# Raw-Bass kernel for the pairwise bilinear interaction: PE matmuls with bias in PSUM, products split between VectorE and GpSimd, double-buffered tiles

A Trainium2 kernel in raw Bass, reviewed for correctness before it was run.

## The reference

~~~python
import numpy as np
import jax
import jax.numpy as jnp
def _softmax(x, axis=-1):
    return jax.nn.softmax(x, axis=axis)
def _gelu(x):
    return jax.nn.gelu(x, approximate=True)
def _silu(x):
    return jax.nn.silu(x)
def _sigmoid(x):
    return jax.nn.sigmoid(x)
def _layernorm(x, axis=-1, eps=1e-05):
    m = jnp.mean(x, axis=axis, keepdims=True)
    v = jnp.var(x, axis=axis, keepdims=True)
    return (x - m) / jnp.sqrt(v + eps)
def _scatter_add(tgt, idx, src, axis=0):
    return tgt.at[idx].add(src)
def _segment_sum(src, seg, n):
    return jax.ops.segment_sum(src, seg, n)
kernel_name = 'mk_rec_standalone_d1_rec_r8_047562'
def setup_inputs(seed: int=0):
    np.random.seed(seed)
    _w = jnp.asarray
    def _rec_inputs():
        import jax
        import jax.numpy as jnp
        _rk = jax.random.key(seed)
        r_x = -0.000521161 + 1.00038 * jax.random.normal(jax.random.fold_in(_rk, 1), (2048, 26, 32), jnp.float32)
        return r_x
    r_x = _rec_inputs()
    def _L0_rec_setup():
        import jax, jax.numpy as jnp
        import numpy as np
        FIELD_SIZE = 26
        EMBED_DIM = 32
        _I, _J = np.triu_indices(FIELD_SIZE, k=1)
        NUM_PAIRS = _I.shape[0]
        key = jax.random.key(seed)
        k1, k2, k3 = jax.random.split(key, 3)
        B = 512
        x = jax.random.normal(k1, (B, FIELD_SIZE, EMBED_DIM), dtype=jnp.float32)
        W = jax.random.normal(k2, (NUM_PAIRS, EMBED_DIM, EMBED_DIM), dtype=jnp.float32) * (1.0 / np.sqrt(EMBED_DIM))
        b = jax.random.normal(k3, (NUM_PAIRS, EMBED_DIM), dtype=jnp.float32) * 0.01
        return {'x': x, 'W': W, 'b': b}
    _L0_rec_all = _L0_rec_setup()
    _L0_rec_in = {k: v for k, v in _L0_rec_all.items() if k in ('W', 'b')}
    del _L0_rec_all
    return {'r_x': r_x, 'L0_rec_W': _L0_rec_in['W'], 'L0_rec_b': _L0_rec_in['b']}
def reference(r_x, L0_rec_W, L0_rec_b):
    import jax
    import jax.numpy as jnp
    def _L0_rec_ref(x, W, b):
        import jax, jax.numpy as jnp
        import numpy as np
        FIELD_SIZE = 26
        EMBED_DIM = 32
        _I, _J = np.triu_indices(FIELD_SIZE, k=1)
        NUM_PAIRS = _I.shape[0]
        i_idx = jnp.asarray(_I)
        j_idx = jnp.asarray(_J)
        v_i = x[:, i_idx, :]
        v_j = x[:, j_idx, :]
        t = jnp.einsum('bpd,ped->bpe', v_i, W) + b[None, :, :]
        return t * v_j
    y = _L0_rec_ref(r_x, L0_rec_W, L0_rec_b)
    return y
_drawn_inputs = setup_inputs
def setup_inputs(seed=0):
    import zlib
    import numpy as np
    out = dict(_drawn_inputs(seed))
    spreads = {}
    factors = {'L0_rec_b': 5.587}
    for name, (base, spread) in spreads.items():
        noise = np.random.default_rng([zlib.crc32(name.encode()), seed]).standard_normal(out[name].shape)
        drawn = base * np.exp(spread * noise) if base else spread * noise
        out[name] = jnp.asarray(drawn.astype(out[name].dtype))
    for name, factor in factors.items():
        out[name] = (out[name] * factor).astype(out[name].dtype)
    return out
~~~

## The kernel

A first version; none has passed the check yet.

The kernel computes, for every pair (i, j) of 26 fields, the projection of field i by that pair's 32×32 weight plus a bias, multiplied by field j. It takes the batch in 16 tiles of 128 rows. Each x tile is transposed on the PE, and all pairs of one field form one wide fp32 matmul on a 32-row strip, with the bias added by a K=3 matmul over three bf16 parts. VectorE multiplies most units straight out of PSUM, while ScalarE and GpSimd share the rest. Loads, transposes, compute and stores overlap through counted semaphores.

~~~python
import concourse.bass as bass
from concourse import mybir
from contextlib import ExitStack
def pairwise_bilinear_kernel(nc: bass.Bass, x: bass.AP, W: bass.AP, b: bass.AP, out: bass.AP):
    fp32 = mybir.dt.float32
    bf16 = mybir.dt.bfloat16
    ALU = mybir.AluOpType
    ACT = mybir.ActivationFunctionType
    P = 128
    BATCH, F, D = x.shape
    PAIRS = F * (F - 1) // 2
    TILES = BATCH // P
    COLS = PAIRS * D
    ROWG = P // D
    XG = (F + ROWG - 1) // ROWG
    BANK = 512
    SLOTS = 4
    def npairs(i):
        return F - 1 - i
    first_pair = [sum(npairs(k) for k in range(i)) for i in range(F)]
    w_first = [sum(npairs(k) for k in range(i % ROWG, i, ROWG)) for i in range(F)]
    W_BLOCKS = max(w_first[i] + npairs(i) for i in range(F))
    VEC, GPS, TRN = "v", "g", "t"
    UNITS = [((i,), GPS if i in (3, 7, 11, 15) else VEC) for i in range(18)]
    UNITS.insert(12, ((), TRN))
    UNITS += [((18, 22), GPS), ((19, 23), VEC), ((20,), VEC), ((21,), VEC), ((24,), VEC)]
    assert len(UNITS) % SLOTS == 0
    NU = len(UNITS)
    vec_upto = [sum(o == VEC for _, o in UNITS[:u + 1]) for u in range(NU)]
    gps_upto = [sum(o == GPS for _, o in UNITS[:u + 1]) for u in range(NU)]
    mm_upto = [sum(o != TRN for _, o in UNITS[:u + 1]) for u in range(NU)]
    NV, NG, NM = vec_upto[-1], gps_upto[-1], mm_upto[-1]
    TU = UNITS.index(((), TRN))
    GC = 2
    CHUNKS = [(0, 4), (4, 8), (8, 14), (14, F - 1)]
    NC = len(CHUNKS)
    chunk_of = {i: c for c, (lo, hi) in enumerate(CHUNKS) for i in range(lo, hi)}
    def last_unit(c):
        return max(u for u, (fields, _) in enumerate(UNITS) if any(chunk_of[i] == c for i in fields))
    x_rows = x.rearrange("(t p) f d -> t p (f d)", p=P)
    out_rows = out.rearrange("(t p) c e -> t p (c e)", p=P)
    BR = 104
    assert COLS % BR == 0
    BC = COLS // BR
    b_flat = b.rearrange("c e -> (c e)")
    parts_dram = nc.dram_tensor("bias_parts", [3, COLS], bf16, kind="Internal").ap()
    ctx = ExitStack()
    with ctx:
        def sb(name, shape, dt):
            return ctx.enter_context(nc.sbuf_tensor(name, shape, dt))
        def sem(name):
            return ctx.enter_context(nc.semaphore(name))
        x_sb = [sb(f"x_sb{h}", [P, F * D], fp32) for h in range(2)]
        xT = [sb(f"xT{h}", [P, XG * P], fp32) for h in range(2)]
        out_sb = [sb(f"out_sb{h}", [P, COLS], fp32) for h in range(2)]
        t_sb = [sb(f"t_sb{n}", [P, 2 * BANK], fp32) for n in range(2)]
        W_sb = sb("W_sb", [P, W_BLOCKS * D], fp32)
        bias_rows = sb("bias_rows", [P, COLS], bf16)
        ones = sb("ones", [P, P], bf16)
        ident = sb("ident", [P, P], fp32)
        b_sb = sb("b_sb", [BR, BC], fp32)
        b_rest = sb("b_rest", [BR, BC], fp32)
        b_parts = sb("b_parts", [BR, 3, BC], bf16)
        slot = [ctx.enter_context(nc.psum_tensor(f"slot{s}", [P, 2 * BANK], fp32)) for s in range(SLOTS)]
        x_in = [sem(f"x_in{h}") for h in range(2)]
        w_in = [sem(f"w_in{g}") for g in range(XG)]
        b_in = sem("b_in")
        b_split = sem("b_split")
        parts_out = sem("parts_out")
        bias_in = sem("bias_in")
        ones_set = sem("ones_set")
        ident_set = sem("ident_set")
        x_turned = sem("x_turned")
        xT_ready = sem("xT_ready")
        mm_done = sem("mm_done")
        vec_done = sem("vec_done")
        act_done = sem("act_done")
        gps_done = sem("gps_done")
        stored = [[sem(f"stored{h}_{c}") for c in range(NC)] for h in range(2)]
        block = ctx.enter_context(nc.Block())
        def over_tiles(eng, tile_steps):
            with eng.Fori(0, TILES // 2 - 1) as k:
                for h in range(2):
                    tile_steps(k * 2 + h, k, h, True)
            for h in range(2):
                tile_steps(TILES - 2 + h, TILES // 2 - 1, h, h == 0)
        @block.sync
        def _(sp):
            sp.dma_start(b_sb[:, :], b_flat.rearrange("(r c) -> r c", r=BR)).then_inc(b_in, 16)
            for h in range(2):
                sp.dma_start(x_sb[h][:, :], x_rows[h, :, :]).then_inc(x_in[h], 16)
            sp.wait_ge(b_split, 4)
            sp.dma_start(parts_dram.rearrange("k (r c) -> r k c", r=BR), b_parts[:, :, :]).then_inc(parts_out, 16)
            sp.wait_ge(parts_out, 16)
            for q in range(ROWG):
                sp.dma_start(bias_rows[D * q:D * q + 3, :], parts_dram[:, :]).then_inc(bias_in, 16)
            def store(k, h):
                t = 2 * k + h
                ends = [last_unit(c) for c in range(NC)]
                steps = [(t * P * COLS + first_pair[lo] * D, (t + 1) * NV + vec_upto[u], t * NG + GC + gps_upto[u])
                         for (lo, _), u in zip(CHUNKS, ends)]
                if not isinstance(k, int):
                    steps = [tuple(sp.snap(v) for v in step) for step in steps]
                for c, (lo, hi) in enumerate(CHUNKS):
                    a, z = first_pair[lo] * D, first_pair[hi] * D
                    at, vec, gps = steps[c]
                    sp.wait_ge(vec_done, vec)
                    sp.wait_ge(gps_done, gps)
                    sp.dma_start(bass.AP(out.tensor, at, [[COLS, P], [1, z - a]]),
                                 out_sb[h][:, a:z]).then_inc(stored[h][c], 16)
            def next_load(t, h):
                sp.dma_start(x_sb[h][:, :], x_rows[t + 2, :, :]).then_inc(x_in[h], 16)
            with sp.Fori(0, TILES // 2 - 1) as k:
                for h in range(2):
                    store(k, h)
                    next_load(k * 2 + h, h)
            for h in range(2):
                store(TILES // 2 - 1, h)
            for h in range(2):
                for c in range(NC):
                    sp.wait_ge(stored[h][c], 16 * (TILES // 2))
        @block.gpsimd
        def _(pool):
            nc.gpsimd.memset(ident[:, :], 0.0).then_inc(ident_set, 1)
            pool.wait_ge(ident_set, 1)
            nc.gpsimd.affine_select(out=ident[:, :], in_=ident[:, :], compare_op=ALU.not_equal, fill=1.0,
                                    base=0, pattern=[[-1, P]], channel_multiplier=1).then_inc(ident_set, 1)
            pool.sem_inc(gps_done, GC)
            def tile_steps(t, k, h, more):
                pool.wait_ge(x_in[h], k * 16 + 16)
                for c in range(NC):
                    pool.wait_ge(stored[h][c], k * 16)
                for u, (fields, owner) in enumerate(UNITS):
                    if owner != GPS:
                        continue
                    n = gps_upto[u] - 1
                    pool.wait_ge(act_done, t * NG + NG + gps_upto[u])
                    at = 0
                    for i in fields:
                        w = npairs(i) * D
                        a = first_pair[i] * D
                        last = nc.gpsimd.tensor_tensor(out_sb[h][:, a:a + w], t_sb[(h * NG + n) % 2][:, at:at + w],
                                                       x_sb[h][:, (i + 1) * D:F * D], ALU.mult)
                        at += w
                    last.then_inc(gps_done, 1)
            over_tiles(pool, tile_steps)
        @block.scalar
        def _(act):
            for i in range(F - 1):
                q, a, n = i % ROWG, w_first[i] * D, npairs(i)
                p0 = first_pair[i]
                act.dma_start(W_sb[D * q:D * q + D, a:a + n * D].rearrange("d (c e) -> d c e", e=D),
                              W[p0:p0 + n, :, :].rearrange("c d e -> d c e")).then_inc(w_in[i // ROWG], 16)
            act.sem_inc(act_done, NG)
            def turn_out(h, tile):
                act.wait_ge(x_turned, tile + 1)
                nc.scalar.activation(xT[h][:, :], slot[TU % SLOTS][:, 0:XG * P], ACT.Copy).then_inc(xT_ready, 1)
            turn_out(0, 0)
            def tile_steps(t, k, h, more):
                for u, (fields, owner) in enumerate(UNITS):
                    if owner == TRN and more:
                        turn_out(1 - h, t + 1)
                    if owner == GPS:
                        n = gps_upto[u] - 1
                        w = sum(npairs(i) for i in fields) * D
                        act.wait_ge(mm_done, t * NM + mm_upto[u])
                        act.wait_ge(gps_done, t * NG + n + 1)
                        nc.scalar.activation(t_sb[(h * NG + n) % 2][:, 0:w], slot[u % SLOTS][:, 0:w],
                                             ACT.Copy).then_inc(act_done, 1)
            over_tiles(act, tile_steps)
        @block.vector
        def _(dve):
            nc.vector.memset(ones[:, :], 1.0).then_inc(ones_set, 1)
            dve.wait_ge(b_in, 16)
            nc.vector.tensor_copy(b_parts[:, 0, :], b_sb[:, :]).then_inc(b_split, 1)
            dve.wait_ge(b_split, 1)
            nc.vector.tensor_tensor(b_rest[:, :], b_sb[:, :], b_parts[:, 0, :], ALU.subtract).then_inc(b_split, 1)
            dve.wait_ge(b_split, 2)
            nc.vector.tensor_copy(b_parts[:, 1, :], b_rest[:, :]).then_inc(b_split, 1)
            dve.wait_ge(b_split, 3)
            nc.vector.tensor_tensor(b_parts[:, 2, :], b_rest[:, :], b_parts[:, 1, :], ALU.subtract).then_inc(b_split, 1)
            dve.sem_inc(vec_done, NV)
            def tile_steps(t, k, h, more):
                dve.wait_ge(x_in[h], k * 16 + 16)
                free = set()
                for u, (fields, owner) in enumerate(UNITS):
                    if owner != VEC:
                        continue
                    dve.wait_ge(mm_done, t * NM + mm_upto[u])
                    at = 0
                    for i in fields:
                        if chunk_of[i] not in free:
                            free.add(chunk_of[i])
                            dve.wait_ge(stored[h][chunk_of[i]], k * 16)
                        w = npairs(i) * D
                        a = first_pair[i] * D
                        last = nc.vector.tensor_tensor(out_sb[h][:, a:a + w], slot[u % SLOTS][:, at:at + w],
                                                       x_sb[h][:, (i + 1) * D:F * D], ALU.mult)
                        at += w
                    last.then_inc(vec_done, 1)
            over_tiles(dve, tile_steps)
        @block.tensor
        def _(pe):
            def turn_x(s, h):
                for g in range(XG):
                    n = min(P, F * D - g * P)
                    last = nc.tensor.transpose(slot[s][0:n, g * P:(g + 1) * P], x_sb[h][:, g * P:g * P + n],
                                               ident[:, :])
                last.then_inc(x_turned, 1)
            pe.wait_ge(ident_set, 2)
            pe.wait_ge(x_in[0], 16)
            turn_x(TU % SLOTS, 0)
            pe.wait_ge(ones_set, 1)
            pe.wait_ge(bias_in, 16 * ROWG)
            def tile_steps(t, k, h, more):
                pe.wait_ge(xT_ready, t + 1)
                for u, (fields, owner) in enumerate(UNITS):
                    v = (u - SLOTS) % NU
                    same = int(u >= SLOTS)
                    if UNITS[v][1] == VEC:
                        pe.wait_ge(vec_done, (t + same) * NV + vec_upto[v])
                    elif UNITS[v][1] == GPS:
                        pe.wait_ge(act_done, (t + same) * NG + gps_upto[v])
                    elif more:
                        pe.wait_ge(xT_ready, t + 1 + same)
                    if owner == TRN:
                        if more:
                            pe.wait_ge(x_in[1 - h], k * 16 + 16 + 16 * h)
                            turn_x(u % SLOTS, 1 - h)
                        continue
                    at = 0
                    for i in fields:
                        q = i % ROWG
                        rows = slice(D * q, D * q + D)
                        bias = slice(D * q, D * q + 3)
                        pe.wait_ge(w_in[i // ROWG], 16 * min(ROWG, F - 1 - i // ROWG * ROWG))
                        done = 0
                        w = npairs(i) * D
                        while done < w:
                            m = min(w - done, BANK - at % BANK)
                            ps = slot[u % SLOTS][:, at:at + m]
                            a = first_pair[i] * D + done
                            nc.tensor.matmul(ps, ones[bias, :], bias_rows[bias, a:a + m], start=True, stop=False)
                            a = w_first[i] * D + done
                            g = i // ROWG
                            last = nc.tensor.matmul(ps, xT[h][rows, g * P:(g + 1) * P], W_sb[rows, a:a + m],
                                                    start=False, stop=True)
                            done += m
                            at += m
                    last.then_inc(mm_done, 1)
            over_tiles(pe, tile_steps)
_INS = ['r_x', 'L0_rec_W', 'L0_rec_b']
def kernel(**inputs):
    import numpy as _np
    import concourse.bacc as _bacc
    from concourse import mybir as _mybir
    from concourse.bass_utils import run_bass_kernel_spmd as _run
    nc = _bacc.Bacc("TRN2", target_bir_lowering=False, num_devices=1)
    arrays, args = {}, []
    for name in _INS:
        a = _np.ascontiguousarray(inputs[name])
        arrays[f"in_{name}_dram"] = a
        args.append(nc.dram_tensor(f"in_{name}_dram", a.shape, _mybir.dt.from_np(a.dtype), kind="ExternalInput").ap())
    batch, _, dim = inputs['r_x'].shape
    shape = (batch, inputs['L0_rec_W'].shape[0], dim)
    out = nc.dram_tensor("out_0_dram", shape, _mybir.dt.float32, kind="ExternalOutput").ap()
    pairwise_bilinear_kernel(nc, *args, out)
    r = _run(nc, [arrays], core_ids=[0])
    return r.results[0]["out_0_dram"]
~~~

## The check

The check is the build for the chip, then a run in the instruction-level simulator with its race detector on. The run must end, and the outputs must be finite and agree with the reference within bounds. The ways it can end:

A. it passes
B. a data race: two accesses to the same memory (SBUF, PSUM or DRAM) that nothing orders, a PSUM bank conflict among them
C. a semaphore race: a wait that different increments can meet, or an increment or clear that is not ordered with a wait and can change what the wait sees
D. deadlock or hang: instructions wait on each other for ever, whether the build finds the cycle, the simulator stops, or the run times out
E. NaN or inf turns up in an output or on the way
F. wrong values: finite, but they differ from the reference by more than the check allows
G. a read of memory that was never written or still holds another tile's data, or an access out of bounds
H. the build refuses the kernel: no space, an operand or instruction that the hardware rules do not allow, or a check of the builder such as low-precision accumulation
I. the chip stops the program with an error

## The review, before the run

**Weight layout (least trusted).** The reference contracts `'bpd,ped->bpe'`, so axis 1 of W is the output e and axis 2 is the contraction d.

The kernel loads `W[p0:p0 + n, :, :].rearrange("c d e -> d c e")` into `W_sb[D * q:D * q + D, ...]`. Partition r therefore holds W[p, r, :].

The Trainium skill's TensorE page says a matmul gives lhsT.T @ rhs. With `xT[h][rows, ...]` stationary, column (c, e) becomes Σ_r x[b,i,r]·W[p0+c, r, e]. The reference needs Σ_d x[b,i,d]·W[p0+c, e, d].

Both axes are 32, so no shape check objects. W is random and not symmetric, and `kernel()` only calls `ascontiguousarray`. No later step transposes W. The outputs would be finite and wrong almost everywhere.

**Unwritten PSUM read.** `turn_x` writes group g=6 with n = min(128, 832−768) = 64 partitions. `turn_out` then copies `slot[TU % SLOTS][:, 0:XG * P]`, which is all 128 partitions and 896 columns.

At the first turn, slot 0 partitions 64–127 of columns 768–895 have never been written. Unit 0 later covers columns up to 800, but 800–895 on those partitions stay unwritten for the whole run. The copy puts NaN into `xT`.

Only field 24 uses g=6, on rows 0–31, so the NaN never reaches a matmul. If the simulator rejects NaN in any instruction, this stops the run before the comparison. If it judges only outputs, it is harmless.

**Unit counts.** There are 24 units: NV=18, NG=5, NM=23, TU=12 (slot 0). All 25 fields are covered.

**PSUM slots.** Four slots of two banks fill PSUM. Before reusing a slot, PE waits for the consumer of unit u−4. For example, u=16 waits `xT_ready >= t+2`. On the last tile, where no turn happens, u=12 has already waited for unit 8. Safe.

**Row strips.** The paired fields 18/22 and 19/23 share q, so no bank has two row tiles in flight. Each matmul stays within one bank. A later `start=True` in the same bank clears only bits of a finished group.

**Preset counters.** `sem_inc(vec_done, NV)`, `act_done` NG and `gps_done` GC=2 shift the counts. Store waits of (t+1)·18+vec_upto and t·5+2+gps_upto match. ScalarE's wait t·5+n+1 is exactly completion of the job two earlier, so the two `t_sb` buffers are safe.

**out_sb.** VectorE waits `stored[h][chunk] >= k*16` before its first write in each chunk, and GpSimd waits on all four chunks. Each half makes 8 stores per chunk, so the final wait of 128 matches.

**x_sb and xT.** `next_load` follows the waits on every consumer of the tile. PE's `k*16+16+16*h` names the next tile's load. `x_turned` fires after the preceding tile's matmuls, which protects `xT[1-h]`.

**Other DMA semaphores.** `w_in` and `bias_in` are waited for at their full totals. `parts_out` orders the DRAM round trip.

**Deadlock.** The load of tile t+1 needs only tile t−1 finished. PE at tile t can wait for it without a cycle.

**Space and operands.** SBUF use is about 137 KiB per partition. Strips start at 0/32/64/96, transposes are fp32 to fp32, GpSimd reads SBUF only, and each VectorE multiply has one PSUM input.

**Bias.** The parts are b rounded to bf16, then two residuals. The K=3 sum of ones restores b to near fp32. The identity comes from memset and `affine_select` with a wait between them.

The ordering looks sound. The weight orientation is a certain numerical error; only an earlier stop on the unwritten PSUM rows would hide it.

A 2%, B 5%, C 2%, D 3%, E 18%, F 50%, G 14%, H 5%, I 1%.

Forecast: F.

## The result

The version read memory that it had not written, or went out of bounds.

~~~text
RuntimeError: Attempt to read data for psum tensor slot0 (id: 1) accessed memory that's partially uninitialized
~~~

## The repair

A later version passed the same check. Against the failing version:

~~~diff
--- before.py
+++ after.py
@@ -17,8 +17,10 @@
     SLOTS = 4
     def npairs(i):
         return F - 1 - i
+    x_col = [min(g * P, F * D - P) for g in range(XG)]
+    row_group = [(i * D - x_col[i // ROWG]) // D for i in range(F)]
     first_pair = [sum(npairs(k) for k in range(i)) for i in range(F)]
-    w_first = [sum(npairs(k) for k in range(i % ROWG, i, ROWG)) for i in range(F)]
+    w_first = [sum(npairs(k) for k in range(i) if row_group[k] == row_group[i]) for i in range(F)]
     W_BLOCKS = max(w_first[i] + npairs(i) for i in range(F))
     VEC, GPS, TRN = "v", "g", "t"
     UNITS = [((i,), GPS if i in (3, 7, 11, 15) else VEC) for i in range(18)]
@@ -31,7 +33,6 @@
     mm_upto = [sum(o != TRN for _, o in UNITS[:u + 1]) for u in range(NU)]
     NV, NG, NM = vec_upto[-1], gps_upto[-1], mm_upto[-1]
     TU = UNITS.index(((), TRN))
-    GC = 2
     CHUNKS = [(0, 4), (4, 8), (8, 14), (14, F - 1)]
     NC = len(CHUNKS)
     chunk_of = {i: c for c, (lo, hi) in enumerate(CHUNKS) for i in range(lo, hi)}
@@ -55,6 +56,7 @@
         out_sb = [sb(f"out_sb{h}", [P, COLS], fp32) for h in range(2)]
         t_sb = [sb(f"t_sb{n}", [P, 2 * BANK], fp32) for n in range(2)]
         W_sb = sb("W_sb", [P, W_BLOCKS * D], fp32)
+        W_raw = sb("W_raw", [P, W_BLOCKS * D], fp32)
         bias_rows = sb("bias_rows", [P, COLS], bf16)
         ones = sb("ones", [P, P], bf16)
         ident = sb("ident", [P, P], fp32)
@@ -63,7 +65,8 @@
         b_parts = sb("b_parts", [BR, 3, BC], bf16)
         slot = [ctx.enter_context(nc.psum_tensor(f"slot{s}", [P, 2 * BANK], fp32)) for s in range(SLOTS)]
         x_in = [sem(f"x_in{h}") for h in range(2)]
-        w_in = [sem(f"w_in{g}") for g in range(XG)]
+        w_in = sem("w_in")
+        w_turned = sem("w_turned")
         b_in = sem("b_in")
         b_split = sem("b_split")
         parts_out = sem("parts_out")
@@ -78,8 +81,12 @@
         gps_done = sem("gps_done")
         stored = [[sem(f"stored{h}_{c}") for c in range(NC)] for h in range(2)]
         block = ctx.enter_context(nc.Block())
+        def later(n):
+            return not isinstance(n, int) or n > 0
         def over_tiles(eng, tile_steps):
-            with eng.Fori(0, TILES // 2 - 1) as k:
+            for h in range(2):
+                tile_steps(h, 0, h, True)
+            with eng.Fori(1, TILES // 2 - 1) as k:
                 for h in range(2):
                     tile_steps(k * 2 + h, k, h, True)
             for h in range(2):
@@ -97,10 +104,12 @@
             def store(k, h):
                 t = 2 * k + h
                 ends = [last_unit(c) for c in range(NC)]
-                steps = [(t * P * COLS + first_pair[lo] * D, (t + 1) * NV + vec_upto[u], t * NG + GC + gps_upto[u])
+                steps = [(t * P * COLS + first_pair[lo] * D, t * NV + vec_upto[u], t * NG + gps_upto[u])
                          for (lo, _), u in zip(CHUNKS, ends)]
                 if not isinstance(k, int):
-                    steps = [tuple(sp.snap(v) for v in step) for step in steps]
+                    for at, vec, gps in steps:
+                        for value in (at * 4, vec, gps):
+                            sp.compute_val(value)
                 for c, (lo, hi) in enumerate(CHUNKS):
                     a, z = first_pair[lo] * D, first_pair[hi] * D
                     at, vec, gps = steps[c]
@@ -110,7 +119,10 @@
                                  out_sb[h][:, a:z]).then_inc(stored[h][c], 16)
             def next_load(t, h):
                 sp.dma_start(x_sb[h][:, :], x_rows[t + 2, :, :]).then_inc(x_in[h], 16)
-            with sp.Fori(0, TILES // 2 - 1) as k:
+            for h in range(2):
+                store(0, h)
+                next_load(h, h)
+            with sp.Fori(1, TILES // 2 - 1) as k:
                 for h in range(2):
                     store(k, h)
                     next_load(k * 2 + h, h)
@@ -125,16 +137,16 @@
             pool.wait_ge(ident_set, 1)
             nc.gpsimd.affine_select(out=ident[:, :], in_=ident[:, :], compare_op=ALU.not_equal, fill=1.0,
                                     base=0, pattern=[[-1, P]], channel_multiplier=1).then_inc(ident_set, 1)
-            pool.sem_inc(gps_done, GC)
             def tile_steps(t, k, h, more):
                 pool.wait_ge(x_in[h], k * 16 + 16)
-                for c in range(NC):
-                    pool.wait_ge(stored[h][c], k * 16)
+                if later(k):
+                    for c in range(NC):
+                        pool.wait_ge(stored[h][c], k * 16)
                 for u, (fields, owner) in enumerate(UNITS):
                     if owner != GPS:
                         continue
                     n = gps_upto[u] - 1
-                    pool.wait_ge(act_done, t * NG + NG + gps_upto[u])
+                    pool.wait_ge(act_done, t * NG + gps_upto[u])
                     at = 0
                     for i in fields:
                         w = npairs(i) * D
@@ -147,11 +159,10 @@
         @block.scalar
         def _(act):
             for i in range(F - 1):
-                q, a, n = i % ROWG, w_first[i] * D, npairs(i)
+                q, a, n = row_group[i], w_first[i] * D, npairs(i)
                 p0 = first_pair[i]
-                act.dma_start(W_sb[D * q:D * q + D, a:a + n * D].rearrange("d (c e) -> d c e", e=D),
-                              W[p0:p0 + n, :, :].rearrange("c d e -> d c e")).then_inc(w_in[i // ROWG], 16)
-            act.sem_inc(act_done, NG)
+                act.dma_start(W_raw[D * q:D * q + D, a:a + n * D].rearrange("e (c d) -> e c d", d=D),
+                              W[p0:p0 + n, :, :].rearrange("c e d -> e c d")).then_inc(w_in, 16)
             def turn_out(h, tile):
                 act.wait_ge(x_turned, tile + 1)
                 nc.scalar.activation(xT[h][:, :], slot[TU % SLOTS][:, 0:XG * P], ACT.Copy).then_inc(xT_ready, 1)
@@ -164,7 +175,8 @@
                         n = gps_upto[u] - 1
                         w = sum(npairs(i) for i in fields) * D
                         act.wait_ge(mm_done, t * NM + mm_upto[u])
-                        act.wait_ge(gps_done, t * NG + n + 1)
+                        if later(t) or n >= 2:
+                            act.wait_ge(gps_done, t * NG + n - 1)
                         nc.scalar.activation(t_sb[(h * NG + n) % 2][:, 0:w], slot[u % SLOTS][:, 0:w],
                                              ACT.Copy).then_inc(act_done, 1)
             over_tiles(act, tile_steps)
@@ -179,7 +191,11 @@
             nc.vector.tensor_copy(b_parts[:, 1, :], b_rest[:, :]).then_inc(b_split, 1)
             dve.wait_ge(b_split, 3)
             nc.vector.tensor_tensor(b_parts[:, 2, :], b_rest[:, :], b_parts[:, 1, :], ALU.subtract).then_inc(b_split, 1)
-            dve.sem_inc(vec_done, NV)
+            dve.wait_ge(w_in, 16 * (F - 1))
+            for q in range(ROWG):
+                n = max(w_first[i] + npairs(i) for i in range(F - 1) if row_group[i] == q) * D
+                rows = slice(D * q, D * q + D)
+                nc.vector.transpose(W_sb[rows, 0:n], W_raw[rows, 0:n]).then_inc(w_turned, 1)
             def tile_steps(t, k, h, more):
                 dve.wait_ge(x_in[h], k * 16 + 16)
                 free = set()
@@ -189,7 +205,7 @@
                     dve.wait_ge(mm_done, t * NM + mm_upto[u])
                     at = 0
                     for i in fields:
-                        if chunk_of[i] not in free:
+                        if later(k) and chunk_of[i] not in free:
                             free.add(chunk_of[i])
                             dve.wait_ge(stored[h][chunk_of[i]], k * 16)
                         w = npairs(i) * D
@@ -203,26 +219,27 @@
         def _(pe):
             def turn_x(s, h):
                 for g in range(XG):
-                    n = min(P, F * D - g * P)
-                    last = nc.tensor.transpose(slot[s][0:n, g * P:(g + 1) * P], x_sb[h][:, g * P:g * P + n],
+                    last = nc.tensor.transpose(slot[s][:, g * P:(g + 1) * P], x_sb[h][:, x_col[g]:x_col[g] + P],
                                                ident[:, :])
                 last.then_inc(x_turned, 1)
             pe.wait_ge(ident_set, 2)
             pe.wait_ge(x_in[0], 16)
             turn_x(TU % SLOTS, 0)
             pe.wait_ge(ones_set, 1)
+            pe.wait_ge(w_turned, ROWG)
             pe.wait_ge(bias_in, 16 * ROWG)
             def tile_steps(t, k, h, more):
                 pe.wait_ge(xT_ready, t + 1)
                 for u, (fields, owner) in enumerate(UNITS):
                     v = (u - SLOTS) % NU
-                    same = int(u >= SLOTS)
-                    if UNITS[v][1] == VEC:
-                        pe.wait_ge(vec_done, (t + same) * NV + vec_upto[v])
-                    elif UNITS[v][1] == GPS:
-                        pe.wait_ge(act_done, (t + same) * NG + gps_upto[v])
-                    elif more:
-                        pe.wait_ge(xT_ready, t + 1 + same)
+                    tv = t if u >= SLOTS else t - 1
+                    if u >= SLOTS or later(t):
+                        if UNITS[v][1] == VEC:
+                            pe.wait_ge(vec_done, tv * NV + vec_upto[v])
+                        elif UNITS[v][1] == GPS:
+                            pe.wait_ge(act_done, tv * NG + gps_upto[v])
+                        elif more:
+                            pe.wait_ge(xT_ready, tv + 2)
                     if owner == TRN:
                         if more:
                             pe.wait_ge(x_in[1 - h], k * 16 + 16 + 16 * h)
@@ -230,10 +247,9 @@
                         continue
                     at = 0
                     for i in fields:
-                        q = i % ROWG
+                        q = row_group[i]
                         rows = slice(D * q, D * q + D)
                         bias = slice(D * q, D * q + 3)
-                        pe.wait_ge(w_in[i // ROWG], 16 * min(ROWG, F - 1 - i // ROWG * ROWG))
                         done = 0
                         w = npairs(i) * D
                         while done < w:
~~~

## Which parts matter

Each of these was run through the same check:

- the repair without its part at lines 182 to 207 (from `dve.sem_inc(vec_done, NV)`) of the failing version: read memory that it had not written, or went out of bounds, as before

## Why

The fault is a transpose that writes less than the copy behind it reads. `turn_x` sizes each group with `n = min(P, F * D - g * P)` and writes `slot[s][0:n, g * P:(g + 1) * P]`. F * D is 26 · 32 = 832, so groups 0 to 5 write 128 partitions. Group 6 writes only 832 − 768 = 64. `turn_out` then copies `slot[TU % SLOTS][:, 0:XG * P]`, which is all 128 partitions and 896 columns. TU is 12, so the slot is slot0.

The order of events makes the failure certain at the first turn. PE calls `turn_x(TU % SLOTS, 0)` before the tile loop, and this is the first write to slot0. It then waits at `pe.wait_ge(xT_ready, t + 1)` before any matmul. ScalarE first raises `xT_ready` by running `turn_out(0, 0)`. When that copy reads slot0, partitions 64–127 of columns 768–895 have never been written. It is also slot0's first reader, so the message "psum tensor slot0 ... partially uninitialized" fits this instruction and no earlier one.

The repair removes the cause with `x_col`, which starts the last group at min(768, 832 − 128) = 704. `turn_x` then transposes `x_sb[h][:, x_col[g]:x_col[g] + P]` into all 128 partitions of every group. Every element that `turn_out` copies now has a writer. This is a cure: the extra rows hold real x columns, and nothing is filled in to quiet the check.

Field 24 now sits at (768 − 704) / 32 = strip 2 of group 6, where it used to be strip 0. `row_group`, the new `w_first`, and `q = row_group[i]` in the weight load and the matmuls follow from that move. The bias already lies in all four strips.

The part that was run bundles several changes. Lines 182 to 207 of the failing version cover the DVE preset, the new weight transposes, one `stored` guard and the `turn_x` lines. Without them the run failed with the same kind of result. In that variant PE would wait for `w_turned`, which nothing raises, so no matmul could read the unwritten `W_sb`. The slot0 copy is therefore the read that fits. The run does not separate `turn_x` from its neighbours; the code does.

The other edits do not touch this read. They remove the counter presets (`sem_inc`, `GC`), peel the first trip with `later`, and replace `snap` with `compute_val`. No run shows whether any of them was needed to pass.

The change of weights, `W_raw` followed by `nc.vector.transpose`, mends a second fault. The failing version puts W's axis 1 on the partitions, but `'bpd,ped->bpe'` contracts axis 2. By reading, the outputs would have been wrong. The failing run stopped before any comparison, so that is not run.

A smaller change for the reported fault alone would copy the first 768 columns on all partitions and the last 128 on partitions 0–63 only (not run). It would leave the weight orientation wrong.

## On a chip

The unwritten read itself should do no harm: the Trainium skill's PSUM page says PSUM reads 0.0 for the first kernel of a fresh process and otherwise keeps data from earlier use, and by the code the stale rows land in strips of `xT` that no matmul reads, since only field 24 uses group 6, on rows 0–31. The weight orientation, which the failing run never reached, would give wrong outputs on a chip; this rests on the code and the reference.

## The review in hindsight

The review found the cause with the right numbers: 64 partitions written, 128 copied, slot0, at the first turn. It forecast F and gave G only 14%.

The step that went wrong is "The copy puts NaN into `xT`", followed by "If it judges only outputs, it is harmless." It assumed the copy would run and pass NaN along, and weighed only a check on NaN values or on outputs. A refusal of the read itself was not considered there, though the 14% for G and the closing words "an earlier stop on the unwritten PSUM rows" left room for it.

The code gave the order. `turn_out(0, 0)` runs before the first matmul, while a value comparison comes after all sixteen tiles. With a definite unwritten read at the start and a definite value error at the end, the early one decides how the version fails first.

The weight finding is supported by the repair, which loads W with e on the partitions, as the failing version did, and then transposes it, though no run measured the wrong values.

## What to carry to other kernels

When a dimension does not divide by the tile, compare the extent written in the last group with the extent that the next instruction reads, on partitions as well as columns. A copy that includes unwritten PSUM rows stops the run in this check even if nobody uses those rows later. When two faults are found, order them by when the machine meets them: a bad read in the prologue comes before any comparison of outputs. Shifting the last group back so that it overlaps the one before keeps every tile full, but the strip offsets of its fields must move in every consumer.
